# A change to a kernel

A Trainium2 kernel in raw Bass. Each change is traced through the code before it is run; then its result is given, and at the end why.

## The inputs

From the reference program:

~~~python
kernel_name = 'mk_vit_tower_d1_tok_img4096_r4_6351e1'
~~~

The reference program's inputs, by name, type and shape:

~~~text
x: float32 [32, 128, 64, 2]
L0_tok_log_dt: float32 [128]
L0_tok_B: float32 [128, 64, 2]
L0_tok_inv_A_real: float32 [128, 64]
L0_tok_A_imag: float32 [128, 64]
L0_attn_weight: float32 [1024, 1024]
L0_attn_bias: float32 [1024]
L0_ffn_W: float32 [1024, 1024]
L0_ffn_b: float32 [1024]
L0_ffn_A: float32 [4, 8, 1024]
L0_ffn_Bm: float32 [4, 1024, 8]
L0_ffn_Wr: float32 [4, 1024]
~~~

## The kernel

This version passes the check below. Parts that the changes do not touch are left out, as marked.

~~~python
from contextlib import ExitStack
from math import factorial, log, pi
import concourse.bass as bass
from concourse import mybir
F32 = mybir.dt.float32
F32R = mybir.dt.float32r
F16 = mybir.dt.float16
BF16 = mybir.dt.bfloat16
U32 = mybir.dt.uint32
ALU = mybir.AluOpType
ACT = mybir.ActivationFunctionType
AX = mybir.AxisListType
P = 128
C, H, N = 32, 128, 64
L = 1024
E, R = 4, 8
ER = E * R
G = ER + E
KB = L // P
HT = 8
TT = HT * C
TILES = H // HT
SUB = TT // P
HS = P // C
KL = 3 * ER + 2
HALF = L // 2
# ... lines 27 to 35 left out
LN2 = log(2)
LN2_HI = 0.693359375
LN2_LO = LN2 - LN2_HI
EXPS = 14
# ... lines 40 to 45 stand in the diff
PRE = EXPS + 40
def at_least(engine, semaphore, value):
    if isinstance(value, int) and value <= 0:
        return
    engine.wait_ge(semaphore, value)
def program(nc, x, log_dt, B, inv_A_real, A_imag, attn_w, attn_b, ffn_w, ffn_b, lora_a, lora_b,
            gate_w, out):
    with ExitStack() as ctx:
        def sb(name, shape, dt=F32):
            return ctx.enter_context(nc.sbuf_tensor(name, shape, dt))
        def sem(name):
            return ctx.enter_context(nc.semaphore(name))
        wa_hi = sb("wa_hi", [P, KB, L], F16)
        wa_lo = sb("wa_lo", [P, KB, L], F16)
        wf_hi = sb("wf_hi", [P, KB, L], F16)
        wf_lo = sb("wf_lo", [P, KB, L], F16)
        wg = sb("wg", [P, KB, 2, G], F16)
        lb = sb("lb", [KL, L], F32R)
        ident = sb("ident", [P, P])
# ... lines 65 to 79 left out
        scale = sb("scale", [P, 2])
# ... lines 81 to 92 left out
        h2_tok = sb("h2_tok", [P, SUB, L])
        xn = sb("xn", [P, L])
        x2 = sb("x2", [P, SUB, L])
# ... lines 96 to 102 left out
        lora_split = sb("lora_split", [P, KL], F32R)
        lora_t = sb("lora_t", [KL, P], F32R)
        params = sb("params", [P, 1280])
        spare = sb("spare", [P, L])
        stage = sb("stage", [P, KB, L])
# ... lines 108 to 114 stand in the diff
            return x1[:, :].bitcast(F16).rearrange("p (s k t) -> p s k t", s=2, k=KB)[:, part, :, :]
        def x2_part(i, part):
            return x2[:, i, :].bitcast(F16).rearrange("p (s k t) -> p s k t", s=2, k=KB)[:, part, :, :]
        ps_g1 = ctx.enter_context(nc.psum_tensor("ps_g1", [P, 2, HALF], F32))
        ps_g2 = ctx.enter_context(nc.psum_tensor("ps_g2", [P, 2, HALF], F32))
        ps_a = ctx.enter_context(nc.psum_tensor("ps_a", [P, 2, HALF], F32))
        ps_x = ctx.enter_context(nc.psum_tensor("ps_x", [P, HALF], F32))
        ps_p = ctx.enter_context(nc.psum_tensor("ps_p", [P, HALF], F32))
        def whole(ps):
            return ps[:, :, :].rearrange("p a b -> p (a b)")
# ... lines 125 to 134 left out
        s_wload = [sem(f"weight_block_loaded_{n}") for n in range(2 * KB)]
        s_wg = sem("lora_a_loaded")
        s_wgn = sem("lora_a_loaded_for_norm")
        s_norm = sem("weight_squares_summed")
# ... lines 139 to 145 stand in the diff
        s_wg_t = sem("lora_a_transposed")
        s_wg_hi = sem("lora_a_hi_done")
        s_wg_lo = sem("lora_a_lo_done")
        s_lb = sem("lora_b_loaded")
        s_lbn = sem("lora_b_split")
        s_lbt = sem("lora_b_transposed")
        s_lb_sb = sem("lora_b_copied")
# ... lines 153 to 159 left out
        s_frac = sem("turn_fractions_ready")
# ... lines 161 to 165 left out
        s_m = sem("m_ready")
# ... lines 167 to 173 left out
        s_xn1, s_xn2 = sem("normalised1_ready"), sem("normalised2_ready")
        s_hi1, s_hi2 = sem("x1_hi_ready"), sem("x2_hi_ready")
        s_lo1, s_lo2 = sem("x1_lo_ready"), sem("x2_lo_ready")
        s_x1, s_x2 = sem("x1_transposed"), sem("x2_transposed")
        s_g1 = sem("attn_product_done")
        s_h2 = sem("h2_ready")
# ... lines 180 to 191 left out
        attn_rows = attn_w.rearrange("(j p) i -> j p i", p=P)
        ffn_rows = ffn_w.rearrange("(j p) i -> j p i", p=P)
        attn_slots = [h2_tok[:, 0, :], h2_tok[:, 1, :], xn[:, :], x2[:, 0, :], x2[:, 1, :], result[:, 0, :],
                      result[:, 1, :], spare[:, :]]
# ... lines 196 to 210 stand in the diff
                "m_im": m_im[:, :, :].rearrange("p a b -> p (a b)")}
        used = dict.fromkeys(area, 0)
        def scratch(where, *shape):
            n = 1
# ... lines 215 to 244 left out
        lbn = params[:, KB * ER:KB * (ER + KL)].bitcast(F32R).rearrange("p (a b) -> p a b", b=KL)
        lbb = params[:, KB * (ER + KL):KB * (ER + KL + 1)]
# ... lines 247 to 254 left out
        def _(sp):
            for dst, src in ((ldt, log_dt.rearrange("(h a) -> h a", a=1)), (ia, inv_A_real), (ai, A_imag),
                             (bb, B)):
                sp.dma_start(dst, src).then_inc(s_small, 16)
            def load_x(T):
                at_least(sp, s_xt, T)
# ... lines 261 to 266 stand in the diff
                sp.dma_start_transpose(x1_part(0), by_token(x1_tok[:, :], 0)).then_inc(s_x1, 16)
                sp.wait_ge(s_lo1, 2 * t + i + 1)
                sp.dma_start_transpose(x1_part(1), by_token(x1_tok[:, :], 1)).then_inc(s_x1, 16)
            def turn_x2(t, i):
                at_least(sp, s_g2, 2 * t + i - 1)
                sp.wait_ge(s_hi2, 2 * t + i + 1)
                sp.dma_start_transpose(x2_part(i, 0), by_token(x2_tok, 0)).then_inc(s_x2, 16)
                sp.wait_ge(s_lo2, 2 * t + i + 1)
                sp.dma_start_transpose(x2_part(i, 1), by_token(x2_tok, 1)).then_inc(s_x2, 16)
            def store(t, i):
                sp.wait_ge(s_result, 2 * t + i + 1)
                for q in range(HS):
                    sp.dma_start(out_rows[HT * t + HS * i + q, :, :], result[q * C:(q + 1) * C, i, :])\
                        .then_inc(s_out[i], 16)
            def load_lora_a(rows, landed):
                sp.dma_start(rows[0:ER, :], lora_a.rearrange("e r i -> (e r) i")).then_inc(landed, 16)
                sp.dma_start(rows[ER:G, :], gate_w).then_inc(landed, 16)
            for n in range(KB):
                sp.dma_start(raw_block(n), attn_rows[n]).then_inc(s_wload[n], 16)
            load_x(0)
            sp.dma_start(bias_bc[:, :], attn_b.unsqueeze(0).broadcast_to((P, L))).then_inc(s_bias, 16)
            for n in range(KB, 2 * KB):
                sp.dma_start(raw_block(n), ffn_rows[n - KB]).then_inc(s_wload[n], 16)
            sp.wait_ge(s_pre_dve, PRE)
            load_lora_a(wg_norm_rows, s_wgn)
            sp.wait_ge(s_pre_pe, 2)
            for j in range(KB):
                sp.dma_start(lbm[:, j, :].rearrange("p (e r) -> p e r", e=E),
                             lora_b[:, j * P:(j + 1) * P, :].rearrange("e p r -> p e r")).then_inc(s_lb, 16)
            sp.dma_start(lbb, ffn_b.rearrange("(j p) -> p j", p=P),
                         allow_slow_non_contiguous=True).then_inc(s_lb, 16)
# ... lines 298 to 306 stand in the diff
            turn_x2(0, 1)
            for t in range(1, TILES):
                for i in range(SUB):
                    store(t - 1, i)
# ... lines 311 to 317 left out
            for o in range(2):
                sp.wait_ge(s_result_last, o + 1)
                for q in range(HS if o == 0 else 2):
                    sp.dma_start(out_rows[HT * t + HS + q, :, o * HALF:(o + 1) * HALF],
                                 result[q * C:(q + 1) * C, 1, o * HALF:(o + 1) * HALF]).then_inc(s_out[1], 16)
            sp.wait_ge(s_out[0], 64 * TILES)
            sp.wait_ge(s_out[1], 64 * (TILES - 1) + 128)
        @block.tensor
        def _(pe):
            def turn_x(T):
                pe.wait_ge(s_x, 64 * T + 64)
                at_least(pe, s_xt_sb, T)
                for part in range(2):
                    for i in range(SUB):
                        rows = x_raw[:, i, :, :].rearrange("p d (n r) -> p r (d n)", r=2)[:, part, :]
                        mm = pe.transpose(ps_x[:, part * TT + i * P:part * TT + (i + 1) * P], rows,
                                          ident[:, :])
                mm.then_inc(s_xt, 1)
            def s4(T, i):
                if isinstance(T, int) and (T, i) == (0, 0):
                    pe.wait_ge(s_u_0, 1)
                else:
                    pe.wait_ge(s_u, T + 1)
                pe.wait_ge(s_m, 2 * T + i + 1)
                at_least(pe, s_xn1, 2 * T + i)
                for a in range(KB):
                    for q in range(HS):
                        mm = pe.matmul(ps_a[q * C:(q + 1) * C, a // 4, (a % 4) * P:(a % 4 + 1) * P],
                                       m[:, i, q, a * C:(a + 1) * C], u[:, HS * i + q, :], start=True, stop=True)
                mm.then_inc(s_s4, 1)
            def attn_part(t, i, ks, halves=(0, 1)):
                for k in ks:
                    for part, ws in ((0, wa_hi), (0, wa_lo), (1, wa_hi)):
                        for o in halves:
                            mm = pe.matmul(ps_g1[:, o, :], x1_part(part)[:, k, :], ws[:, k, o * HALF:(o + 1) * HALF],
                                           start=k == 0 and part == 0 and ws is wa_hi,
                                           stop=k == KB - 1 and part == 1)
                return mm
            def attn(t, i):
                pe.wait_ge(s_x1, 32 * (2 * t + i + 1))
                at_least(pe, s_h2, 2 * t + i)
                attn_part(t, i, range(KB)).then_inc(s_g1, 1)
            def add_squares(rows, ps_low, ps_high, first, last):
                for k in range(KB):
                    part = rows[:, k * P:(k + 1) * P]
                    mm = pe.matmul((ps_low, ps_high)[k // 4][:, k % 4 * P:(k % 4 + 1) * P], part, part,
                                   start=first and k % 4 == 0, stop=last and k % 4 == 3)
                return mm
            def square_attn(first, end):
                for n in range(first, end):
                    pe.wait_ge(s_wload[n], 16)
                    mm = add_squares(raw_block(n), ps_g2[:, 0, :], ps_g2[:, 1, :], n == 0, n == KB - 1)
                if end == KB:
                    mm.then_inc(s_norm, 1)
            def square_ffn(first, end):
                for n in range(first, end):
                    pe.wait_ge(s_wload[n], 16)
                    add_squares(raw_block(n), ps_x, ps_p, n == KB, False)
            def square_lora_a():
# ... lines 377 to 383 stand in the diff
                mm.then_inc(s_wt, 1)
            def project(t, i):
                pe.wait_ge(s_x2, 32 * (2 * t + i + 1))
                at_least(pe, s_lora_sb, 2 * t + i)
                x2_hi, x2_lo = x2_part(i, 0), x2_part(i, 1)
                for k in range(KB):
                    pe.matmul(ps_p[:, 0:2 * G], x2_hi[:, k, :], wg[:, k, :, :].rearrange("p a b -> p (a b)"),
                              start=k == 0, stop=False)
                    mm = pe.matmul(ps_p[:, 0:G], x2_lo[:, k, :], wg_hi[:, k, :], start=False, stop=k == KB - 1)
                mm.then_inc(s_proj, 1)
            def ffn_part(t, i, ks):
                if 0 in ks:
                    at_least(pe, s_result, 2 * t + i)
                x2_hi, x2_lo = x2_part(i, 0), x2_part(i, 1)
                for k in ks:
                    for xs, ws in ((x2_hi, wf_hi), (x2_hi, wf_lo), (x2_lo, wf_hi)):
                        for o in range(2):
                            pe.matmul(ps_g2[:, o, :], xs[:, k, :], ws[:, k, o * HALF:(o + 1) * HALF],
                                      start=k == 0 and xs is x2_hi and ws is wf_hi, stop=False)
            def turn_lora(t, i):
                pe.wait_ge(s_soft, 6 * (2 * t + i) + 6)
                pe.transpose(ps_p[0:KL, P:2 * P], lora_split[:, :].bitcast(F32), ident[:, :])\
                    .then_inc(s_lora_t, 1)
            def ffn_end(t, i):
                pe.wait_ge(s_lora_sb, 2 * t + i + 1)
                for o in range(2):
                    mm = pe.matmul(ps_g2[:, o, :], lora_t[:, :], lb[:, o * HALF:(o + 1) * HALF],
                                   start=False, stop=True)
                mm.then_inc(s_g2, 1)
# ... lines 413 to 425 stand in the diff
            pe.wait_ge(s_const, 3)
            pe.wait_ge(s_pre_dve, EXPS + 1)
            pe.transpose(ps_p[:, 0:P], zr.rearrange("p a b -> p (a b)"), ident[:, :]).then_inc(s_pre_pe, 1)
            pe.wait_ge(s_pre_dve, EXPS + 8)
            pe.transpose(ps_a[:, 0, 0:P], zt.rearrange("p a b -> p (a b)"), ident[:, :]).then_inc(s_pre_pe, 1)
            square_attn(2, KB)
            turn_x(0)
            pe.wait_ge(s_pre_act, 6)
            for first, dst, ready in ((0, ps_g1, PRE - 1), (N, ps_a, PRE)):
                pe.wait_ge(s_pre_dve, ready)
                for a in range(KB):
                    mm = pe.transpose(dst[:, a // 4, (a % 4) * P:(a % 4 + 1) * P], qn[:, a, first:first + 2 * N],
                                      ident[:, :])
                mm.then_inc(s_pre_pe, 1)
            pe.wait_ge(s_q, 1)
            turn_weight(0)
            pe.wait_ge(s_xt_sb, 1)
            pe.wait_ge(s_pre_act, 3)
            square_ffn(KB, KB + 2)
            pe.wait_ge(s_diag, 1)
# ... lines 446 to 507 stand in the diff
            def step(t, i):
                b = before(t, i)
                s4(*after(t, i))
                attn(t, i)
                project(*b)
                ffn_part(*b, range(0, 6))
                turn_lora(*b)
                ffn_part(*b, range(6, KB))
                ffn_end(*b)
            with pe.Fori(1, TILES - 1) as t:
                turn_x(t + 1)
# ... lines 519 to 522 left out
            attn(t, 1)
# ... lines 524 to 529 left out
            pe.wait_ge(s_h2, 2 * TILES)
            for o in range(2):
# ... lines 532 to 539 left out
                pe.matmul(ps_g1[:, o, :], lora_t[:, :], lb[:, cols], start=False, stop=True).then_inc(s_g2_last, 1)
        @block.scalar
        def _(act):
            def copy_x(T):
                act.wait_ge(s_xt, T + 1)
                at_least(act, s_terms, 4 * T)
                act.activation(x_t[:, :, :].rearrange("p a b -> p (a b)"), ps_x[:, :], ACT.Copy)\
                    .then_inc(s_xt_sb, 1)
            def phases(T):
                for k in range(HT):
                    a = act.activation(phase[:, k, :], steps_b[:, :], ACT.Identity,
                                       scale=z_turn[:, T * HT + k:T * HT + k + 1], bias=quarter[:, :])
                a.then_inc(s_quarter, 1)
# ... lines 553 to 556 left out
            def second_decays():
                act.wait_ge(s_u, 1)
                for k in range(HT):
                    a = act.activation(decay[:, k, :], steps_b[:, :], ACT.Exp, scale=z_re[:, HT + k:HT + k + 1])
                a.then_inc(s_decay, 1)
# ... lines 562 to 568 left out
            def sines(T):
                act.wait_ge(s_frac, T + 1)
                act.activation(turn[:, :, :], turn[:, :, :], ACT.Sin, scale=-BELOW_TWO_PI).then_inc(s_sin, 1)
                act.preload_act_table_set("natural_log_exp_and_others")
# ... lines 573 to 580 left out
            def rstd_guess(T, i, stat, ready, log, done):
                act.wait_ge(ready, 2 * T + i + 1)
                act.activation(stat[:, 3:4], stat[:, 2:3], ACT.Ln, bias=eps[:, :], scale=1 / L).then_inc(log, 1)
                act.wait_ge(log, 2 * T + i + 1)
                act.activation(stat[:, 4:5], stat[:, 3:4], ACT.Exp, scale=-0.5).then_inc(done, 1)
            def high_1(T, i):
                act.wait_ge(s_xn1, 2 * T + i + 1)
                at_least(act, s_x1, 32 * (2 * T + i))
                act.activation(by_token(x1_tok[:, :], 0), y[:, :], ACT.Copy).then_inc(s_hi1, 1)
            def high_2(t, i):
                act.wait_ge(s_xn2, 2 * t + i + 1)
                at_least(act, s_x2, 32 * (2 * t + i))
                act.activation(by_token(x2_tok, 0), xn[:, :], ACT.Copy).then_inc(s_hi2, 1)
            def gate_exp(t, i):
# ... lines 595 to 608 stand in the diff
            act.wait_ge(s_pre_dve, EXPS + 1)
            act.activation(th, zr[:, 0, :], ACT.Tanh, scale=0.5).then_inc(s_pre_act, 1)
            act.activation(ex, zr[:, 0, :], ACT.Exp).then_inc(s_pre_act, 1)
            act.wait_ge(s_pre_pe, 1)
            act.activation(z_re[:, :], ps_p[:, 0:P], ACT.Copy).then_inc(s_pre_act, 1)
# ... lines 614 to 620 left out
            act.activation(sn, ph, ACT.Sin, scale=-BELOW_TWO_PI)
            act.wait_ge(s_pre_dve, EXPS + 13)
            act.activation(cs, ph_k, ACT.Sin, bias=half_pi[:, :], scale=-BELOW_TWO_PI).then_inc(s_pre_act, 1)
            act.wait_ge(s_pre_pe, 2)
            act.activation(z_turn[:, :], ps_a[:, 0, 0:P], ACT.Copy).then_inc(s_pre_act, 1)
            act.wait_ge(s_pre_act, 6)
            phases(0)
            copy_x(0)
            act.wait_ge(s_bias, 16)
            act.activation(bias_bc[:, :], bias_bc[:, :], ACT.Copy, accum_out=bias_stat[:, 0:1])\
                .then_inc(s_bias_act, 1)
            act.wait_ge(s_pre_pe, 3)
            act.activation(q1[:, :, :].rearrange("p a b -> p (a b)"), whole(ps_g1), ACT.Copy).then_inc(s_q, 1)
            act.wait_ge(s_pre_pe, 4)
            act.activation(q2[:, :, :].rearrange("p a b -> p (a b)"), whole(ps_a), ACT.Copy).then_inc(s_q, 1)
            sines(0)
            first_decays(1)
# ... lines 638 to 677 stand in the diff
            def step(t, i, waves):
                n = after(t, i)
                square_1(*n)
# ... lines 681 to 685 left out
                if waves:
                    sines(t + 1)
                square_2(t, i)
                rstd_guess(t, i, stat_2, s_ssq2, s_log2, s_y2)
                gate_exp(*before(t, i))
# ... lines 691 to 707 left out
        def _(pool):
            pool.memset(ident[:, :], 0.0).then_inc(s_wall, 1)
# ... lines 710 to 720 left out
            def waves(T):
                pool.wait_ge(s_frac, T)
# ... lines 723 to 735 left out
        def _(dve):
# ... lines 737 to 818 left out
            def round_turns(T):
                dve.wait_ge(s_quarter, T + 1)
                dve.tensor_scalar(turn[:, :, :], phase[:, :, :], MAGIC, MAGIC, ALU.add, ALU.subtract)\
                    .then_inc(s_round, 1)
                dve.wait_ge(s_round, T + 1)
                dve.tensor_tensor(turn[:, :, :], turn[:, :, :], phase[:, :, :], ALU.subtract).then_inc(s_frac, 1)
            def make_u(T):
                dve.wait_ge(s_sin, T + 1)
                dve.wait_ge(s_decay, T + 1)
                at_least(dve, s_s4, 2 * T)
# ... lines 829 to 833 left out
                dve.tensor_tensor(u[:, heads, :], decay[:, heads, :], turn[:, heads, :], ALU.mult)\
                    .then_inc((s_u_0, s_u)[half], 1)
            def make_m(T, i):
                J = 2 * T + i
                dve.wait_ge(s_xt_sb, T + 1)
                at_least(dve, s_s4, J - 1)
                for part, dst in enumerate((m[:, i, :, :], m_im[:, :, :])):
                    c = x_t[:, part, i * P:(i + 1) * P].rearrange("p (h c) -> p h c", h=HS)\
                        .unsqueeze(2).broadcast_to((P, HS, KB, C))
                    f = (q1, q2)[part][:, :, columns(T, i)].rearrange("p a h -> p h a")\
                        .unsqueeze(3).broadcast_to((P, HS, KB, C))
                    if isinstance(T, int) and J == 0:
                        dve.wait_ge(s_q, part + 1)
                    dve.tensor_tensor(dst.rearrange("p h (a c) -> p h a c", a=KB), c, f, ALU.mult)\
                        .then_inc(s_terms, 1)
                dve.wait_ge(s_terms, 2 * J + 2)
                dve.tensor_tensor(m[:, i, :, :], m[:, i, :, :], m_im[:, :, :], ALU.add).then_inc(s_m, 1)
            def keep_h(T, i):
                J = 2 * T + i
                dve.wait_ge(s_s4, J + 1)
                dve.scalar_tensor_tensor(out=h_tok[:, i, :], in0=whole(ps_a), scalar=1.0, in1=bias_bc[:, :],
                                         op0=ALU.mult, op1=ALU.add, accum_out=stat_1[:, 0:1]).then_inc(s_htok, 1)
                dve.wait_ge(s_htok, J + 1)
                dve.tensor_scalar(stat_1[:, 1:2], stat_1[:, 0:1], -1 / L, bias_stat[:, 3:4], ALU.mult, ALU.add)\
                    .then_inc(s_nm1, 1)
            def newton(J, stat, guess, step_done):
                dve.wait_ge(guess, J + 1)
                dve.tensor_scalar(stat[:, 5:6], stat[:, 2:3], 1 / L, EPS, ALU.mult, ALU.add).then_inc(step_done, 1)
                dve.wait_ge(step_done, 4 * J + 1)
                dve.tensor_scalar(stat[:, 6:7], stat[:, 4:5], stat[:, 4:5], stat[:, 5:6], ALU.mult, ALU.mult)\
                    .then_inc(step_done, 1)
                dve.wait_ge(step_done, 4 * J + 2)
                dve.tensor_scalar(stat[:, 6:7], stat[:, 6:7], -0.5 * XSCALE, 1.5 * XSCALE, ALU.mult, ALU.add)\
                    .then_inc(step_done, 1)
                dve.wait_ge(step_done, 4 * J + 3)
                dve.tensor_scalar(stat[:, 7:8], stat[:, 6:7], stat[:, 4:5], None, ALU.mult).then_inc(step_done, 1)
                dve.wait_ge(step_done, 4 * J + 4)
            def normalise_1(T, i):
                J = 2 * T + i
                newton(J, stat_1, s_y1, s_nw1)
                at_least(dve, s_lo1, J)
                dve.tensor_scalar(y[:, :], whole(ps_a), stat_1[:, 1:2], stat_1[:, 7:8],
                                  ALU.add, ALU.mult).then_inc(s_xn1, 1)
            def low_1(T, i):
                dve.wait_ge(s_hi1, 2 * T + i + 1)
                at_least(dve, s_x1, 32 * (2 * T + i))
                dve.tensor_tensor(by_token(x1_tok[:, :], 1), y[:, :], by_token(x1_tok[:, :], 0), ALU.subtract)\
                    .then_inc(s_lo1, 1)
            def keep_h2(t, i):
                j = 2 * t + i
                dve.wait_ge(s_g1, j + 1)
                at_least(dve, s_result, j - 1)
                dve.scalar_tensor_tensor(out=h2_tok[:, i, :], in0=whole(ps_g1), scalar=unscale[:, 0:1],
                                         in1=h_tok[:, i, :], op0=ALU.mult, op1=ALU.add,
                                         accum_out=stat_2[:, 0:1]).then_inc(s_h2, 1)
                dve.wait_ge(s_h2, j + 1)
                dve.tensor_scalar(stat_2[:, 1:2], stat_2[:, 0:1], -1 / L, None, ALU.mult).then_inc(s_nm2, 1)
            def normalise_2(t, i):
                j = 2 * t + i
                newton(j, stat_2, s_y2, s_nw2)
                at_least(dve, s_lo2, j)
                dve.tensor_scalar(xn[:, :], h2_tok[:, i, :], stat_2[:, 1:2], stat_2[:, 7:8], ALU.add, ALU.mult)\
                    .then_inc(s_xn2, 1)
            def low_2(t, i):
                dve.wait_ge(s_hi2, 2 * t + i + 1)
                at_least(dve, s_x2, 32 * (2 * t + i))
                dve.tensor_tensor(by_token(x2_tok, 1), xn[:, :], by_token(x2_tok, 0), ALU.subtract)\
                    .then_inc(s_lo2, 1)
            def gate_begin(t, i):
                k = 6 * (2 * t + i)
                dve.wait_ge(s_proj, 2 * t + i + 1)
                dve.tensor_copy(proj[:, :], ps_p[:, 0:G]).then_inc(s_proj_sum, 1)
                dve.wait_ge(s_proj_sum, 2 * (2 * t + i) + 1)
                dve.tensor_tensor(proj[:, :], proj[:, :], ps_p[:, G:2 * G], ALU.add).then_inc(s_proj_sum, 1)
                dve.wait_ge(s_proj_sum, 2 * (2 * t + i) + 2)
                dve.tensor_reduce(stat_g[:, 0:1], proj[:, ER:G], AX.X, ALU.max).then_inc(s_soft, 1)
                dve.wait_ge(s_soft, k + 1)
                dve.tensor_scalar(stat_g[:, 1:2], stat_g[:, 0:1], unscale[:, 1:2], -1.0, ALU.mult, ALU.mult)\
                    .then_inc(s_soft, 1)
            def gate_end(t, i):
                k = 6 * (2 * t + i)
                dve.wait_ge(s_gexp, 2 * t + i + 1)
                dve.reciprocal(stat_g[:, 3:4], stat_g[:, 2:3]).then_inc(s_soft, 1)
                dve.wait_ge(s_soft, k + 3)
                dve.scalar_tensor_tensor(out=lora[:, :].rearrange("p (e r) -> p e r", e=E),
                                         in0=proj[:, 0:ER].rearrange("p (e r) -> p e r", e=E),
                                         scalar=stat_g[:, 3:4],
                                         in1=gates[:, :].unsqueeze(2).broadcast_to((P, E, R)), op0=ALU.mult,
                                         op1=ALU.mult).then_inc(s_soft, 1)
                dve.wait_ge(s_soft, k + 4)
                at_least(dve, s_lora_t, 2 * t + i)
                dve.tensor_copy(lora_split[:, 0:2 * ER].rearrange("p (a b) -> p a b", a=2),
                                lora[:, :].unsqueeze(1).broadcast_to((P, 2, ER))).then_inc(s_soft, 1)
                dve.wait_ge(s_soft, k + 5)
                dve.tensor_tensor(lora_split[:, 2 * ER:3 * ER], lora[:, :],
                                  lora_split[:, 0:ER].bitcast(F32), ALU.subtract).then_inc(s_soft, 1)
            def copy_lora(t, i):
                dve.wait_ge(s_lora_t, 2 * t + i + 1)
                at_least(dve, s_g2, 2 * t + i)
                dve.tensor_copy(lora_t[:, :], ps_p[0:KL, P:2 * P]).then_inc(s_lora_sb, 1)
            def finish(t, i):
                dve.wait_ge(s_g2, 2 * t + i + 1)
                at_least(dve, s_out[i], 64 * t)
                dve.scalar_tensor_tensor(out=result[:, i, :], in0=whole(ps_g2), scalar=unscale[:, 1:2],
                                         in1=h2_tok[:, i, :], op0=ALU.mult, op1=ALU.add).then_inc(s_result, 1)
            def weight_norms(k, pieces):
                dve.wait_ge(s_norm, k + 1)
                for j, ps in enumerate(pieces):
                    cols = slice(j * ps.shape[1], (j + 1) * ps.shape[1])
                    blocks = ps.shape[1] // P
                    a = dve.scalar_tensor_tensor(out=y[:, cols].rearrange("p (k o) -> p k o", o=P),
                                                 in0=ps.rearrange("p (k o) -> p k o", o=P), scalar=1.0,
                                                 in1=ident[:, :].unsqueeze(1).broadcast_to((P, blocks, P)),
                                                 op0=ALU.mult, op1=ALU.mult, accum_out=norms[:, 2 * k + j:2 * k + j + 1])
                a.then_inc(s_diag, 1)
                dve.wait_ge(s_diag, k + 1)
                dve.tensor_reduce(top[:, k, 0:1], norms[:, 2 * k:2 * k + len(pieces)], AX.X, ALU.max)\
                    .then_inc(s_top, 1)
            def split_scales(k):
                pw, sc, un = power[:, k:k + 1], scale[:, k:k + 1], unscale[:, k:k + 1]
                dve.wait_ge(s_wall, k + 2)
                dve.tensor_scalar(pw, top[:, k, 1:2], 1e-30, None, ALU.max).then_inc(s_power, 1)
                dve.wait_ge(s_power, 5 * k + 1)
                dve.tensor_scalar(pw.bitcast(U32), pw.bitcast(U32), 1, EXPONENT, ALU.logical_shift_right,
                                  ALU.bitwise_and)\
                    .then_inc(s_power, 1)
                dve.wait_ge(s_power, 5 * k + 2)
                dve.reciprocal(sc, pw).then_inc(s_power, 1)
                dve.wait_ge(s_power, 5 * k + 3)
# ... lines 963 to 977 stand in the diff
                at_least(dve, s_out[1], 64 * (TILES - 1))
                dve.scalar_tensor_tensor(out=result[:, 1, cols], in0=ps_g1[:, o, :], scalar=unscale[:, 1:2],
                                         in1=h2_tok[:, 1, cols], op0=ALU.mult, op1=ALU.add)\
                    .then_inc(s_result_last, 1)
            def split_lora_b():
                dve.wait_ge(s_lb, 16 * (KB + 1))
                dve.tensor_scalar(lbm, lbm, LORA_SCALE, None, ALU.mult)
                dve.tensor_scalar(lbb, lbb, bias_stat[:, 1:2], None, ALU.subtract).then_inc(s_lbn, 1)
                dve.wait_ge(s_lbn, 1)
                dve.tensor_copy(lbn[:, :, 0:ER], lbm)
                dve.tensor_copy(lbn[:, :, 2 * ER:3 * ER], lbm)
                dve.tensor_copy(lbn[:, :, KL - 2:KL - 1], lbb.unsqueeze(2)).then_inc(s_lbn, 1)
                dve.wait_ge(s_lbn, 2)
                dve.tensor_tensor(lbn[:, :, ER:2 * ER], lbm, lbn[:, :, 0:ER].bitcast(F32), ALU.subtract)
                dve.tensor_tensor(lbn[:, :, KL - 1:KL], lbb.unsqueeze(2), lbn[:, :, KL - 2:KL - 1].bitcast(F32),
                                  ALU.subtract).then_inc(s_lbn, 1)
            round_turns(0)
            dve.wait_ge(s_pre_dve, PRE)
            weight_norms(0, [whole(ps_g2)])
            make_m(0, 0)
            make_first_u(0)
            dve.wait_ge(s_bias_act, 1)
            dve.tensor_scalar(bias_stat[:, 1:2], bias_stat[:, 0:1], -1 / L, None, ALU.mult).then_inc(s_bias_dve, 1)
            split_scales(0)
            dve.wait_ge(s_bias_act, 2)
# ... lines 1003 to 1050 stand in the diff
                keep_h(*n)
                if following:
                    make_m(t + 1, i)
                normalise_1(*n)
                if waves:
                    round_turns(t + 1)
# ... lines 1057 to 1060 left out
                gate_begin(*b)
                normalise_2(t, i)
                gate_end(*b)
                low_2(t, i)
                copy_lora(*b)
# ... lines 1066 to 1099 left out
~~~

## The check

Each version is built for the chip and then run in the instruction-level simulator with its race detector on. The run must end, and the outputs must be finite and agree with the reference within bounds. A version can fail by a data race, a semaphore race, a deadlock, NaN or inf, wrong values, a read of memory that it has not written, or a refusal by the build. The simulator fills memory that was never written with NaN and refuses most reads of bytes that still belong to an earlier tile.

## Change 1, to the kernel above

~~~diff
--- before.py
+++ after.py
@@ -40,6 +40,7 @@
 NOT_SIGN = 0x7FFFFFFF
 EXPONENT = 0x7F800000
 ROOT = 2.0 ** 64
+SPLITS = (0, 1, 2, 3, 8, 4, 9, 5, 6, 10, 7, 11, 12, 13, 14, 15)
 BELOW_PI = 3.1415925
 BELOW_TWO_PI = 6.283185
 NA = KB + 2
@@ -108,7 +109,7 @@
         wg_hi, wg_lo = wg[:, :, 0, :], wg[:, :, 1, :]
         proj = params[:, 1100:1100 + G]
         turn, u = turn_u[:, 0, :, :], turn_u[:, 1, :, :]
-        x2_tok = stage[:, 0, :]
+        x2_tok = stage[:, KB - 2, :]
         def by_token(buffer, part):
             return buffer.bitcast(F16).rearrange("p (s l) -> p s l", s=2)[:, part, :]
         def x1_part(part):
@@ -139,7 +140,8 @@
         s_diag = sem("weight_norms_read")
         s_top = sem("weight_top_over_blocks")
         s_wall = sem("weight_top_over_partitions")
-        s_wt = sem("weight_block_transposed")
+        s_wt = sem("attn_weight_block_transposed")
+        s_wf = sem("ffn_weight_transposed")
         s_power = sem("weight_power_done")
         s_whi = sem("weight_hi_done")
         s_wlo = sem("weight_lo_done")
@@ -196,15 +198,21 @@
         wg_rows, wg_norm_rows = spare[0:G, :], x1[0:G, :]
         def raw_block(n):
             return attn_slots[n] if n < KB else stage[:, n - KB, :]
-        def weight_columns(n, part, ks):
-            w = ((wa_hi, wa_lo), (wf_hi, wf_lo))[n // KB][part]
-            return w[:, ks, n % KB * P:(n % KB + 1) * P]
-        def turned_pieces(n):
-            ps = (ps_g1, ps_g2, ps_g1, ps_g2, ps_a, ps_g2, ps_g2, None,
-                  ps_g2, None, ps_g2, None, ps_a, ps_g2, None, ps_g2)[n]
+        def attn_columns(n, part, ks):
+            return (wa_hi, wa_lo)[part][:, ks, n * P:(n + 1) * P]
+        def attn_pieces(n):
+            ps = (ps_g1, ps_g2, ps_g1, ps_g2, ps_a, None, ps_g2, None)[n]
             if ps is None:
                 return [(ps_x[:, :], slice(0, 4)), (ps_p[:, :], slice(4, KB))]
             return [(whole(ps), slice(0, KB))]
+        def ffn_split(n, part):
+            if n < KB + 2:
+                return by_token((h2_tok, x2)[n - KB][:, 1, :], part)
+            return by_token(stage[:, n - KB - 2, :], part)
+        def ffn_columns(n, part):
+            return (wf_hi, wf_lo)[part][:, :, (n - KB) * P:(n - KB + 1) * P]
+        def split_done(n):
+            return SPLITS.index(n) + 1
         area = {"y": y[:, :], "x1_tok": x1_tok[:, :], "params": params[:, :], "x1": x1[:, :],
                 "m": m[:, :, :, :].rearrange("p a b c -> p (a b c)"),
                 "h_tok": h_tok[:, :, :].rearrange("p a b -> p (a b)"),
@@ -261,6 +269,11 @@
                 for i in range(SUB):
                     for twice in range(2):
                         sp.dma_start(x_raw[:, i, twice, :], x_rows[columns(T, i), :, :]).then_inc(s_x, 16)
+            def turn_weights(first, end):
+                for n in range(first, end):
+                    for part, ready in enumerate((s_whi, s_wlo)):
+                        sp.wait_ge(ready, split_done(n))
+                        sp.dma_start_transpose(ffn_columns(n, part), ffn_split(n, part)).then_inc(s_wf, 16)
             def turn_x1(t, i):
                 at_least(sp, s_g1, 2 * t + i)
                 sp.wait_ge(s_hi1, 2 * t + i + 1)
@@ -298,9 +311,12 @@
             sp.wait_ge(s_norm, 2)
             turn_x1(0, 0)
             load_x(1)
+            turn_weights(KB, KB + 3)
             sp.wait_ge(s_wt, KB)
             load_lora_a(wg_rows, s_wg)
+            turn_weights(KB + 3, KB + 4)
             turn_x1(0, 1)
+            turn_weights(KB + 4, 2 * KB)
             turn_x2(0, 0)
             load_x(2)
             turn_x1(1, 0)
@@ -377,7 +393,7 @@
                 pe.wait_ge(s_wgn, 32)
                 add_squares(wg_norm_rows, ps_x, ps_p, False, True).then_inc(s_norm, 1)
             def turn_weight(n):
-                for ps, ks in turned_pieces(n):
+                for ps, ks in attn_pieces(n):
                     for k in range(ks.start, ks.stop):
                         mm = pe.transpose(ps[:, (k - ks.start) * P:(k - ks.start + 1) * P],
                                           raw_block(n)[:, k * P:(k + 1) * P], ident[:, :])
@@ -413,13 +429,13 @@
             def turn_lora_a():
                 pe.wait_ge(s_wg, 32)
                 for k in range(KB):
-                    mm = pe.transpose(ps_a[:, 0, k * G:(k + 1) * G], wg_rows[:, k * P:(k + 1) * P], ident[0:G, 0:G])
+                    mm = pe.transpose(ps_p[:, k * G:(k + 1) * G], wg_rows[:, k * P:(k + 1) * P], ident[0:G, 0:G])
                 mm.then_inc(s_wg_t, 1)
             def turn_lora_b():
                 pe.wait_ge(s_lbn, 3)
                 for o in range(2):
                     for j in range(4):
-                        mm = pe.transpose(ps_a[0:KL, o, j * P:(j + 1) * P], lbn[:, 4 * o + j, :].bitcast(F32),
+                        mm = pe.transpose(ps_g2[0:KL, o, j * P:(j + 1) * P], lbn[:, 4 * o + j, :].bitcast(F32),
                                           ident[:, :])
                     mm.then_inc(s_lbt, 1)
             square_attn(0, 2)
@@ -446,62 +462,39 @@
             turn_weight(1)
             pe.wait_ge(s_q, 2)
             s4(0, 0)
-            square_ffn(KB + 2, KB + 5)
-            pe.wait_ge(s_wlo, 1)
+            square_ffn(KB + 2, 2 * KB)
+            square_lora_a()
+            pe.wait_ge(s_wlo, split_done(0))
             turn_weight(2)
-            square_ffn(KB + 5, 2 * KB)
-            square_lora_a()
-            pe.wait_ge(s_wlo, 2)
+            pe.wait_ge(s_wlo, split_done(1))
             turn_weight(3)
             pe.wait_ge(s_xn1, 1)
             turn_weight(4)
+            pe.wait_ge(s_diag, 2)
+            turn_weight(5)
             pe.wait_ge(s_x1, 32)
-            pe.wait_ge(s_wlo, 4)
+            pe.wait_ge(s_wlo, split_done(3))
             attn_part(0, 0, range(0, 1), (0,))
-            turn_weight(5)
+            turn_weight(6)
             attn_part(0, 0, range(1, 5), (0,))
-            pe.wait_ge(s_wlo, 5)
+            pe.wait_ge(s_wlo, split_done(4))
             s4(0, 1)
             attn_part(0, 0, range(5, KB), (0,))
-            pe.wait_ge(s_wlo, 6)
-            turn_weight(6)
-            pe.wait_ge(s_diag, 2)
+            pe.wait_ge(s_wlo, split_done(5))
             turn_weight(7)
-            pe.wait_ge(s_wlo, KB)
-            attn_part(0, 0, range(0, 2), (1,))
-            turn_weight(8)
-            turn_weight(9)
-            attn_part(0, 0, range(2, KB), (1,)).then_inc(s_g1, 1)
-            pe.wait_ge(s_wlo, 9)
-            turn_weight(10)
-            pe.wait_ge(s_wlo, 10)
-            turn_weight(11)
-            pe.wait_ge(s_xn1, 2)
-            turn_weight(12)
-            pe.wait_ge(s_x1, 64)
-            pe.wait_ge(s_h2, 1)
-            attn_part(0, 1, range(0, 2))
-            pe.wait_ge(s_wlo, 11)
-            turn_weight(13)
-            attn_part(0, 1, range(2, 4))
-            pe.wait_ge(s_wlo, 12)
-            turn_weight(14)
-            pe.wait_ge(s_wlo, 13)
+            pe.wait_ge(s_wlo, split_done(7))
+            attn_part(0, 0, range(KB), (1,)).then_inc(s_g1, 1)
+            turn_x(1)
             turn_lora_a()
-            attn_part(0, 1, range(4, 6))
-            pe.wait_ge(s_wlo, 14)
-            turn_weight(15)
+            attn(0, 1)
+            turn_lora_b()
+            s4(1, 0)
+            pe.wait_ge(s_wg_hi, 1)
             pe.wait_ge(s_wg_lo, 1)
-            turn_lora_b()
-            attn_part(0, 1, range(6, KB)).then_inc(s_g1, 1)
-            pe.wait_ge(s_wlo, 15)
-            turn_x(1)
             project(0, 0)
-            pe.wait_ge(s_wlo, 2 * KB)
-            ffn_part(0, 0, range(0, 4))
             pe.wait_ge(s_lb_sb, 2)
-            s4(1, 0)
-            ffn_part(0, 0, range(4, 6))
+            pe.wait_ge(s_wf, 32 * KB)
+            ffn_part(0, 0, range(0, 6))
             turn_lora(0, 0)
             ffn_part(0, 0, range(6, KB))
             ffn_end(0, 0)
@@ -595,14 +588,22 @@
                 act.wait_ge(s_soft, 6 * (2 * t + i) + 2)
                 act.activation(gates[:, :], proj[:, ER:G], ACT.Exp, scale=unscale[:, 1:2], bias=stat_g[:, 1:2],
                                accum_out=stat_g[:, 2:3]).then_inc(s_gexp, 1)
-            def weight_hi(first, end):
-                for n in range(first, end):
-                    act.wait_ge(s_power, 5 * (n // KB) + 5)
+            def attn_hi(*blocks):
+                for n in blocks:
+                    act.wait_ge(s_power, 5)
                     act.wait_ge(s_wt, n + 1)
-                    for ps, ks in turned_pieces(n):
-                        a = act.activation(weight_columns(n, 0, ks), ps.rearrange("p (k o) -> p k o", o=P), ACT.Copy,
-                                           scale=scale[:, n // KB:n // KB + 1])
+                    for ps, ks in attn_pieces(n):
+                        a = act.activation(attn_columns(n, 0, ks), ps.rearrange("p (k o) -> p k o", o=P), ACT.Copy,
+                                           scale=scale[:, 0:1])
                     a.then_inc(s_whi, 1)
+            def ffn_hi(*blocks):
+                for n in blocks:
+                    act.wait_ge(s_power, 10)
+                    if n < KB + 2:
+                        act.wait_ge(s_wt, (2, 5)[n - KB])
+                    else:
+                        act.wait_ge(s_wlo, split_done(n - 2))
+                    act.activation(ffn_split(n, 0), raw_block(n), ACT.Copy, scale=scale[:, 1:2]).then_inc(s_whi, 1)
             act.preload_act_table_set("exp_and_others")
             act.wait_ge(s_fill, 1)
             act.wait_ge(s_small, 64)
@@ -638,40 +639,41 @@
             act.wait_ge(s_bias_dve, 1)
             act.activation(bias_bc[:, :], bias_bc[:, :], ACT.Identity, bias=bias_stat[:, 1:2],
                            accum_out=bias_stat[:, 2:3]).then_inc(s_bias_act, 1)
-            weight_hi(0, 2)
+            attn_hi(0, 1)
             square_1(0, 0)
             rstd_guess(0, 0, stat_1, s_ssq1, s_log1, s_y1)
             high_1(0, 0)
-            weight_hi(2, 6)
-            weight_hi(6, 7)
+            attn_hi(2, 3)
+            ffn_hi(8)
+            attn_hi(4)
+            ffn_hi(9)
+            attn_hi(5, 6)
+            act.wait_ge(s_frac, 1)
+            phases(1)
             square_1(0, 1)
             rstd_guess(0, 1, stat_1, s_ssq1, s_log1, s_y1)
-            weight_hi(7, KB)
+            ffn_hi(10)
+            attn_hi(7)
             high_1(0, 1)
-            weight_hi(KB, KB + 2)
+            ffn_hi(11, 12)
+            copy_x(1)
+            second_decays()
             square_2(0, 0)
             rstd_guess(0, 0, stat_2, s_ssq2, s_log2, s_y2)
-            weight_hi(KB + 2, KB + 4)
-            act.wait_ge(s_wt, KB + 1)
+            ffn_hi(13, 14, 15)
+            act.wait_ge(s_wlo, split_done(14))
             high_2(0, 0)
-            weight_hi(KB + 4, KB + 6)
+            sines(1)
             act.wait_ge(s_wg_t, 1)
-            act.activation(wg_hi, ps_a[:, 0, 0:KB * G].rearrange("p (k o) -> p k o", o=G), ACT.Copy,
+            act.activation(wg_hi, ps_p[:, 0:KB * G].rearrange("p (k o) -> p k o", o=G), ACT.Copy,
                            scale=scale[:, 1:2]).then_inc(s_wg_hi, 1)
-            weight_hi(KB + 6, KB + 7)
-            act.wait_ge(s_frac, 1)
-            phases(1)
             for o in range(2):
                 act.wait_ge(s_lbt, o + 1)
-                act.activation(lb[:, o * HALF:(o + 1) * HALF], ps_a[0:KL, o, :], ACT.Copy).then_inc(s_lb_sb, 1)
-            weight_hi(KB + 7, 2 * KB)
-            copy_x(1)
-            second_decays()
-            sines(1)
-            gate_exp(0, 0)
+                act.activation(lb[:, o * HALF:(o + 1) * HALF], ps_g2[0:KL, o, :], ACT.Copy).then_inc(s_lb_sb, 1)
             square_1(1, 0)
             rstd_guess(1, 0, stat_1, s_ssq1, s_log1, s_y1)
             high_1(1, 0)
+            gate_exp(0, 0)
             square_2(0, 1)
             rstd_guess(0, 1, stat_2, s_ssq2, s_log2, s_y2)
             high_2(0, 1)
@@ -963,15 +965,19 @@
                 dve.tensor_scalar(sc, sc, WSCALE / ROOT, None, ALU.mult).then_inc(s_power, 1)
                 dve.tensor_scalar(un, pw, ROOT / (WSCALE * XSCALE), None, ALU.mult).then_inc(s_power, 1)
                 dve.wait_ge(s_power, 5 * k + 5)
-            def weight_lo(first, end):
-                for n in range(first, end):
-                    dve.wait_ge(s_whi, n + 1)
-                    for ps, ks in turned_pieces(n):
-                        a = dve.scalar_tensor_tensor(out=weight_columns(n, 1, ks),
-                                                     in0=ps.rearrange("p (k o) -> p k o", o=P),
-                                                     scalar=scale[:, n // KB:n // KB + 1],
-                                                     in1=weight_columns(n, 0, ks), op0=ALU.mult, op1=ALU.subtract)
+            def attn_lo(*blocks):
+                for n in blocks:
+                    dve.wait_ge(s_whi, split_done(n))
+                    for ps, ks in attn_pieces(n):
+                        a = dve.scalar_tensor_tensor(out=attn_columns(n, 1, ks),
+                                                     in0=ps.rearrange("p (k o) -> p k o", o=P), scalar=scale[:, 0:1],
+                                                     in1=attn_columns(n, 0, ks), op0=ALU.mult, op1=ALU.subtract)
                     a.then_inc(s_wlo, 1)
+            def ffn_lo(*blocks):
+                for n in blocks:
+                    dve.wait_ge(s_whi, split_done(n))
+                    dve.scalar_tensor_tensor(out=ffn_split(n, 1), in0=raw_block(n), scalar=scale[:, 1:2],
+                                             in1=ffn_split(n, 0), op0=ALU.mult, op1=ALU.subtract).then_inc(s_wlo, 1)
             def finish_last(o):
                 cols = slice(o * HALF, (o + 1) * HALF)
                 dve.wait_ge(s_g2_last, o + 1)
@@ -1003,48 +1009,53 @@
             dve.tensor_scalar(bias_stat[:, 3:4], bias_stat[:, 2:3], 1 / L, None, ALU.mult).then_inc(s_bias_dve, 1)
             dve.wait_ge(s_bias_dve, 2)
             keep_h(0, 0)
-            weight_lo(0, 2)
+            attn_lo(0, 1)
             normalise_1(0, 0)
             low_1(0, 0)
-            weight_lo(2, 5)
+            dve.wait_ge(s_lo1, 1)
+            weight_norms(1, [ps_x[:, :], ps_p[:, :]])
+            attn_lo(2, 3)
+            split_scales(1)
+            ffn_lo(8)
             make_first_u(1)
             make_m(0, 1)
-            weight_lo(5, 6)
-            dve.wait_ge(s_lo1, 1)
-            weight_norms(1, [ps_x[:, :], ps_p[:, :]])
+            attn_lo(4)
+            ffn_lo(9)
+            attn_lo(5)
             keep_h(0, 1)
-            weight_lo(6, KB)
-            split_scales(1)
+            attn_lo(6)
+            ffn_lo(10)
+            attn_lo(7)
             normalise_1(0, 1)
+            ffn_lo(11)
             low_1(0, 1)
-            weight_lo(KB, KB + 2)
+            round_turns(1)
+            ffn_lo(12)
+            dve.wait_ge(s_wf, 32)
             keep_h2(0, 0)
-            weight_lo(KB + 2, KB + 3)
-            normalise_2(0, 0)
-            weight_lo(KB + 3, KB + 4)
-            low_2(0, 0)
-            weight_lo(KB + 4, KB + 6)
-            dve.wait_ge(s_wg_hi, 1)
-            dve.scalar_tensor_tensor(out=wg_lo, in0=ps_a[:, 0, 0:KB * G].rearrange("p (k o) -> p k o", o=G),
-                                     scalar=scale[:, 1:2], in1=wg_hi, op0=ALU.mult, op1=ALU.subtract)\
-                .then_inc(s_wg_lo, 1)
             split_lora_b()
             dve.tensor_scalar(lora_split[:, KL - 2:KL], ones[:, 0:2], scale[:, 1:2], XSCALE, ALU.mult, ALU.mult)\
                 .then_inc(s_lbn, 1)
-            weight_lo(KB + 6, 2 * KB)
-            round_turns(1)
+            ffn_lo(13, 14)
+            normalise_2(0, 0)
+            ffn_lo(15)
+            low_2(0, 0)
             make_m(1, 0)
             make_u(1)
-            gate_begin(0, 0)
-            gate_end(0, 0)
+            dve.wait_ge(s_wg_hi, 1)
+            dve.scalar_tensor_tensor(out=wg_lo, in0=ps_p[:, 0:KB * G].rearrange("p (k o) -> p k o", o=G),
+                                     scalar=scale[:, 1:2], in1=wg_hi, op0=ALU.mult, op1=ALU.subtract)\
+                .then_inc(s_wg_lo, 1)
+            make_m(1, 1)
             keep_h(1, 0)
-            copy_lora(0, 0)
-            make_m(1, 1)
             normalise_1(1, 0)
             low_1(1, 0)
+            gate_begin(0, 0)
             keep_h2(0, 1)
+            gate_end(0, 0)
             normalise_2(0, 1)
             low_2(0, 1)
+            copy_lora(0, 0)
             def step(t, i, following, waves):
                 n, b = after(t, i), before(t, i)
                 finish(t - 1, i)
~~~

### Trace

1. Inventory, in diff order.
- `SPLITS` is added, 16 entries giving `split_done`.
- `x2_tok` moves from `stage[:,0]` to `stage[:,6]`.
- `s_wf` is added beside `s_wt`.
- Attn pieces: blocks 5 and 7 use ps_x/ps_p, 4 uses ps_a, and the rest use ps_g1/ps_g2.
- `ffn_split`: block 8 goes to h2_tok[:,1], 9 to x2[:,1], and 10..15 to stage[:,0..5].
- SP: `turn_weights` issues two DMA transposes per FFN block into wf_hi/wf_lo, each adding 16 to `s_wf`.
- PE: FFN PE transposes are removed, lora_a moves to ps_p, lora_b moves to ps_g2, and turn_x(1) and s4(1,0) move.
- ACT: `attn_hi`/`ffn_hi` and a new order.
- DVE: `attn_lo`/`ffn_lo`, a new order, and `dve.wait_ge(s_wf, 32)`.

2. Do the counts agree with the order? The ACT sequence is 0,1,2,3,8,4,9,5,6,10,7,11,12,13,14,15. The DVE sequence is the same. Both equal `SPLITS`, so split_done(8)=5, (4)=6, (9)=7, (5)=8, (6)=9, (10)=10, (7)=11, (11)=12, (15)=16 are exact on both semaphores.

3. Do the splits overwrite raw data still needed?
- Block 8 takes raw 1's slot, and `ffn_hi` waits s_wt 2, which turn_weight(1) gives.
- Block 9 takes raw 4's slot and waits s_wt 5.
- Block 10 writes stage[0], raw 8, and waits s_wlo 5, which is lo(8). Block 12 writes stage[2], raw 10, and waits 10. Block 15 writes stage[5], raw 13, and waits 14.
- PE squares precede s_norm 2, hence s_power 10, on which `ffn_hi` waits.
- `ffn_lo(n)` waits for hi(n), which carries the same order, and its half of the row is the other f16 half.

4. x2_tok is now stage[6], raw 14. `act.wait_ge(s_wlo, split_done(14))` is 15, so both readers of raw 14 are finished before high_2(0,0). low_2 follows s_hi2. No split lies in stage[6].

5. PSUM reuse on PE.
- turn_weight(2) into ps_g1 waits wlo 1, and turn_weight(3) into ps_g2 waits wlo 2.
- turn_weight(4) into ps_a waits s_xn1 1.
- turn_weight(5) into ps_x/ps_p waits s_diag 2, after weight_norms(1) read them.
- turn_weight(6) into ps_g2 waits wlo 4, and s4(0,1) into ps_a waits wlo 6.
- turn_weight(7) waits wlo 8.
- Half 1 of attn(0,0), turn_x(1) in ps_x and turn_lora_a in ps_p follow wlo 11. The latter uses 8*36=288 columns, within 512.
- turn_lora_b in ps_g2 follows wlo 11, hence lo(6). ffn_part into ps_g2 waits s_lb_sb 2.
- project into ps_p waits s_wg_hi and s_wg_lo.
Every bank has its wait.

6. Could the new order deadlock?
- PE turn_lora_a needs s_wg, so SP must pass turn_weights(8,11), needing splits up to 10, and s_wt 8. ACT hi(10) follows square_1(0,1), which needs s4(0,1), and that needs wlo 6. DVE lo(4) precedes keep_h(0,1). This is free.
- turn_weights(11) needs lo(11). DVE runs it before low_1(0,1), and ACT hi(11) follows high_1(0,1), which needs only xn1 2 and s_x1 32. This is free.
- keep_h2(0,0) waits g1 1, which PE gives before turn_x(1).
- ACT copy_x(1) needs turn_x(1), then square_2(0,0) needs keep_h2(0,0), then hi(13). DVE lo(13) comes after keep_h2.
- sines(1) needs round_turns(1), already issued on DVE. make_u(1) then feeds s4(1,0).
- gate_begin(0,0) waits project(0,0), which needs s_x2 32 and wg_lo, both earlier. gate_exp follows high_1(1,0), and gate_end follows gate_begin and keep_h2(0,1).
- copy_lora needs turn_lora, behind s_wf 256, and SP issues all sixteen transposes before turn_x2(0,0).
No cycle is found. The bodies of square_1, square_2 and waves are left out, so their dump buffers are not judged.

7. Legality of the new transposes: the source is [128,1024] f16 in SBUF, and the destination is [128,8,128] f16 with row step 1024. The dtype is 2 bytes, 128 partitions are used, offsets are multiples of 256 B, and the issuer is SP. All transposes are on one stream, so the X-bar corruption across streams does not arise.

8. Who orders the readers of the splits against later writers? Block 8's split is read by DMA from h2_tok[:,1], and keep_h2(0,1) overwrites that row on DVE. The guard is `dve.wait_ge(s_wf, 32)`. SP runs, for n=8,9,10, `sp.wait_ge(ready, split_done(n))` then a transpose with `.then_inc(s_wf, 16)`. Nothing makes SP wait on s_wf between them. DVE reaches its wait after ffn_lo(12), so wlo is already 13 and blocks 8, 9 and 10 may all be in flight, adding up to 96 or more. Are the first 32 necessarily block 8's? The Trainium skill, in its DMA page, says that a DMA's increments come from up to sixteen engines that finish independently, that completion is not FIFO per issuing engine, and that two DMAs in flight sharing one semaphore can fill each other's count. So 32 can be met with part of block 8 missing and increments of block 9 in place. The question stays open against the code.

9. Does another edge cover it? keep_h2(0,1) waits s_g1 2, from attn(0,1), before PE's `pe.wait_ge(s_wf, 32 * KB)`. gate_begin(0,0) depends on s_proj 1, hence s_x2 32. Those transposes were only issued after block 8's, and no semaphore of block 8 is waited there. Even if that carried the data order, the wait at 32 itself is still met by differing increments. Other DMA waits in the printed code count whole batches (s_x 64*T+64, s_x1 32 per pair, s_lb 144), and weight loads use one semaphore per block in `s_wload`. The 256 on PE is a full total and is sound.

10. Block 9's split in x2[:,1] is rewritten by turn_x2(0,1), which waits s_hi2 2 and s_lo2 2. Neither chain includes a full s_wf wait. s_x2 32, from later transposes on the same rings, suggests that the earlier reads finished. This is a second, weaker place, and it is later than the first.

11. Weighing. Slot reuse, PSUM banks, order and counts hold. The intermediate wait of 32 on `s_wf`, shared by sixteen unserialised transposes, is the fault met first, and it exists on every schedule since SP never waits on `s_wf` between them. The x2[:,1] overwrite ranks behind it. The forecast is a semaphore race. The remaining doubt is whether same-queue DMAs are treated as completing in order.

Verdict before the run: it fails with a semaphore race (chance of passing: 30 in 100).

### Result

The version failed with a semaphore race.

~~~text
SemaphoreRace: DVE (I-2554) waits for semaphore $133 ffn_weight_transposed >= 32, which can be met by SP (I-101) (incremented it to 16), SP (I-103) (incremented it to 32) and also by SP (I-116) (incremented it to 112), SP (I-118) (incremented it to 128): on hardware the wait may pass after either.
~~~

## Trying a fix

Step 8 found it: I-101 and I-103 are block 8's increments to 16 and 32; I-116 and I-118 (112, 128) are block 11's. A semaphore per block supplies identity. Step 10's x2[:, 1, :] reuse likewise gets a wait for block 9.

~~~diff
--- before.py
+++ after.py
@@ -142,5 +142,5 @@
         s_wall = sem("weight_top_over_partitions")
         s_wt = sem("attn_weight_block_transposed")
-        s_wf = sem("ffn_weight_transposed")
+        s_wf = [sem(f"ffn_weight_transposed_{n}") for n in range(KB)]
         s_power = sem("weight_power_done")
         s_whi = sem("weight_hi_done")
@@ -274,5 +274,5 @@
                     for part, ready in enumerate((s_whi, s_wlo)):
                         sp.wait_ge(ready, split_done(n))
-                        sp.dma_start_transpose(ffn_columns(n, part), ffn_split(n, part)).then_inc(s_wf, 16)
+                        sp.dma_start_transpose(ffn_columns(n, part), ffn_split(n, part)).then_inc(s_wf[n - KB], 16)
             def turn_x1(t, i):
                 at_least(sp, s_g1, 2 * t + i)
@@ -321,4 +321,5 @@
             load_x(2)
             turn_x1(1, 0)
+            sp.wait_ge(s_wf[1], 32)
             turn_x2(0, 1)
             for t in range(1, TILES):
@@ -494,5 +495,6 @@
             project(0, 0)
             pe.wait_ge(s_lb_sb, 2)
-            pe.wait_ge(s_wf, 32 * KB)
+            for n in range(KB):
+                pe.wait_ge(s_wf[n], 32)
             ffn_part(0, 0, range(0, 6))
             turn_lora(0, 0)
@@ -1032,5 +1034,5 @@
             round_turns(1)
             ffn_lo(12)
-            dve.wait_ge(s_wf, 32)
+            dve.wait_ge(s_wf[0], 32)
             keep_h2(0, 0)
             split_lora_b()
~~~

Each semaphore now receives exactly two increments of 16, and every wait asks for both, so no other block can meet it. SP's added wait concerns transposes issued long before turn_x2(0, 1), so it closes no cycle. Seven more semaphores are taken. The main doubt is a second fault hidden by the first, in the new order or in a dump buffer of a left-out function. Chance of passing: 77 in 100.

The patched version failed with a data race.

~~~text
RaceCondition: Single-core race (core 0)
WRITE(m_im) without proper synchronization with prior op READ(m_im) which is DVE instruction #143, but this WRITE is only synchronized with DVE instructions through #142.
Prior Instruction I-2600 : DVE TensorTensor wait:S[m_terms_ready]>=6 out=[dt.float32@m_set:[[2048, 128], [1, 1024]]] in=[dt.float32@m_set:[[2048, 128], [1, 1024]], dt.float32@m_im_set:[[1024, 128], [1, 1024]]] op=AluOpType.add  update:S[m_ready]++1
Current Instruction I-2610 : DVE TensorTensor out=[dt.float32@m_im_set:[[1024, 128], [1, 1024]]] in=[dt.float32@x_t_set+384:[[512, 128], [32, 4], [0, 8], [1, 32]], dt.float32@q2_set+12:[[1024, 128], [1, 4], [128, 8], [0, 32]]] op=AluOpType.mult  update:S[m_terms_ready]++1
~~~

### A second try, on top of the first

The semaphore race is gone and a data race that it hid now shows. I-2600 is the add at the end of make_m(1, 0): it waits for s_terms 2 * 2 + 2 = 6, reads m_im and raises s_m to 3. I-2610 is the second product of make_m(1, 1), which overwrites m_im. Its wait at_least(dve, s_s4, J - 1) asks only for 2, so it does not cover the third add. Before the change, keep_h(1, 0) stood between the two calls; it waits for s_s4 3, and s4(1, 0) waits for s_m 3. The change put make_m(1, 1) ahead of keep_h(1, 0), and make_u(1) and the wg_lo operation await nothing that follows that add. A wait for s_m 3 supplies the edge and keeps the new order. The printed earlier make_m calls still have a keep_h between them.

~~~diff
--- before.py
+++ after.py
@@ -1049,4 +1049,5 @@
                                      scalar=scale[:, 1:2], in1=wg_hi, op0=ALU.mult, op1=ALU.subtract)\
                 .then_inc(s_wg_lo, 1)
+            dve.wait_ge(s_m, 3)
             make_m(1, 1)
             keep_h(1, 0)
~~~

The adds of (0, 0), (0, 1) and (1, 0) raise s_m to exactly 3, and the fourth increment comes from DVE after the new wait, so the count is unambiguous. The awaited add is already issued, so no deadlock arises. Printed reuses of y, turn, stat_1, stat_2 and x_t after the reordering have their waits. The remaining doubt is a third fault among the left-out buffers or in the loop. Chance of passing: 80 in 100.

The patched version passed the check.

The run confirms that both reported races are gone; the patched version was not run on a chip. The patch cures both faults and keeps the change's new order. `sp.wait_ge(s_wf[1], 32)` was never tested alone, so its need is not proven. It holds SP, and the stores queued behind, until block 9's transposes have landed. The `s_m` wait could also stand inside `make_m` as `at_least(dve, s_m, J)`.

## Why change 1 failed

The deciding rule is in the Trainium skill's DMA page: a DMA's increments come from up to sixteen independent engines, so a partial total on a shared semaphore does not identify a DMA while later DMAs that raise it may be in flight. An increment beyond the wait's count is harmless only if it is ordered after the wait or after the increments that the wait counts, and here nothing orders block 11's increments after either. Before the change PE transposed the FFN blocks, and no DMA read splits from `h2_tok[:, 1, :]`.

The wait is unsound on a chip as well. Whether bytes would be lost is unclear: `gate_begin(0, 0)` stands before the write in `keep_h2(0, 1)` and depends on `s_x2` 32 from later SP transposes. If these used the same engines, their strongly ordered increments would cover block 8. The printed code does not show the engine count.

The second fault rests on another rule. The Trainium skill's VectorE page says that program order on that engine does not make a read after a write safe, and the checker asks for a wait between a read and the next overwrite by DVE too. The run shows that the checker's rule was broken; whether a chip would overwrite `m_im` before the add had read it is not shown.

The trace in hindsight. Step 8 decided the first fault. Its loop stopped at blocks 8, 9 and 10, giving 96; block 11 extends the total, and "or more" left room for that. Its "wlo is already 13" is loose: `ffn_lo(12)` has been issued but need not have finished, and block 11 needs only 12.

The trace did not examine `make_m(1, 1)`, which the change moves ahead of `keep_h(1, 0)`. The second run shows that the wait for the earlier read of `m_im` was missing, so step 11's "Slot reuse" does not hold for that buffer.

The result settles the doubt in step 11 about same-queue completion for this wait: the checker does not accept it. Step 10's reuse of `x2[:, 1, :]` has a guard in the patched version. No run reported a fault there. Step 6 left the omitted bodies unjudged, and neither reported fault depends on them.

To carry over. When several DMAs that the issuer does not serialise share a semaphore and a consumer waits for only the first ones, check whether later increments can already be in flight. A wait for the full total is sound. A wait for a partial total is sound only if every later increment is ordered after the wait or after the increments that it counts. When a call moves ahead of another on the same engine, check which of the other's waits had covered its buffers.
